# A change to a kernel

A Trainium2 kernel in Tile. Each change is traced through the code before it is run; then its result is given, and at the end why.

## The inputs

From the reference program:

~~~python
kernel_name = 'mk_macaron_d1_jaxref_r4_4761e6'
_drawn_inputs = setup_inputs
def setup_inputs(seed: int=0):
    np.random.seed(seed)
    _w = jnp.asarray
    def _L0_attn_setup():
        import jax, jax.numpy as jnp
        import numpy as np
        H = 256
        B_SZ = 4
        L = 512
        key = jax.random.key(seed)
        ks = jax.random.split(key, 7)
        s_in = 1.0 / np.sqrt(H)
        x = jax.random.normal(ks[0], (B_SZ, L, H), dtype=jnp.float32)
        W_proj = jax.random.uniform(ks[1], (4 * H, H), minval=-s_in, maxval=s_in, dtype=jnp.float32)
        W_delta = jax.random.uniform(ks[2], (H, H), minval=-s_in, maxval=s_in, dtype=jnp.float32)
        b_delta = jax.random.uniform(ks[3], (H,), minval=-s_in, maxval=s_in, dtype=jnp.float32)
        A = 0.02 * jax.random.normal(ks[4], (1, 1, H), dtype=jnp.float32)
        Bp = 0.02 * jax.random.normal(ks[5], (1, H, 1), dtype=jnp.float32)
        D = jnp.ones((1,), dtype=jnp.float32)
        return {'x': x, 'W_proj': W_proj, 'A': A, 'Bp': Bp, 'D': D, 'W_delta': W_delta, 'b_delta': b_delta}
    _L0_attn_in = _L0_attn_setup()
    def _L0_ffn_setup():
        import math
        import jax, jax.numpy as jnp
        import numpy as np
        CAPACITY_FACTOR = 1.25
        key = jax.random.key(seed)
        ks = jax.random.split(key, 5)
        B, S, H, F, E = (4, 1024, 256, 256, 32)
        scale_in = 1.0 / math.sqrt(H)
        scale_mid = 1.0 / math.sqrt(F)
        return {'x': jax.random.normal(ks[0], (B, S, H), dtype=jnp.float32), 'w_router': jax.random.normal(ks[1], (H, E), dtype=jnp.float32) * scale_in, 'w_gate': jax.random.normal(ks[2], (E, H, F), dtype=jnp.float32) * scale_in, 'w_up': jax.random.normal(ks[3], (E, H, F), dtype=jnp.float32) * scale_in, 'w_down': jax.random.normal(ks[4], (E, F, H), dtype=jnp.float32) * scale_mid}
    _L0_ffn_in = _L0_ffn_setup()
    _d = {'L0_attn_x': _L0_attn_in['x'], 'L0_attn_W_proj': _L0_attn_in['W_proj'], 'L0_attn_A': _L0_attn_in['A'], 'L0_attn_Bp': _L0_attn_in['Bp'], 'L0_attn_D': _L0_attn_in['D'], 'L0_attn_W_delta': _L0_attn_in['W_delta'], 'L0_attn_b_delta': _L0_attn_in['b_delta'], 'L0_ffn_w_router': _L0_ffn_in['w_router'], 'L0_ffn_w_gate': _L0_ffn_in['w_gate'], 'L0_ffn_w_up': _L0_ffn_in['w_up'], 'L0_ffn_w_down': _L0_ffn_in['w_down']}
    _x0 = _d['L0_attn_x']
    _d['L0_attn_x'] = jax.random.normal(jax.random.fold_in(jax.random.key(seed), 1), (8, 2048, 256), dtype=_x0.dtype)
    del _x0
    return _d
def setup_inputs(seed=0):
    import zlib
    import numpy as np
    out = dict(_drawn_inputs(seed))
    spreads = {}
    factors = {}
    for name, (base, spread) in spreads.items():
        noise = np.random.default_rng([zlib.crc32(name.encode()), seed]).standard_normal(out[name].shape)
        drawn = base * np.exp(spread * noise) if base else spread * noise
        out[name] = jnp.asarray(drawn.astype(out[name].dtype))
    for name, factor in factors.items():
        out[name] = (out[name] * factor).astype(out[name].dtype)
    return out
~~~

## The kernel

This version passes the check below. Parts that the changes do not touch are left out, as marked.

~~~python
from collections import deque
from contextlib import ExitStack, nullcontext
import concourse.bass as bass
import concourse.tile as tile
from concourse import mybir
from concourse.masks import make_identity
from concourse._compat import with_exitstack
F32 = mybir.dt.float32
F32R = mybir.dt.float32r
F16 = mybir.dt.float16
I32 = mybir.dt.int32
AF = mybir.ActivationFunctionType
ALU = mybir.AluOpType
AX = mybir.AxisListType
PSUM = bass.MemoryType.PSUM
DRAM = bass.MemoryType.DRAM
P = 128
H = 256
E = 32
C = 640
NCH = C // P
T = 16384
# ... lines 23 to 25 left out
G = 8
W1 = H + 5
W3 = H + 4
# ... lines 29 to 31 left out
FG = 5
# ... lines 33 to 37 left out
N_LAST = 1
# ... lines 39 to 42 left out
RS_TURNS = 2
GATE = 2
POS_TURNS = 4
LEAD = 2
AG = (4, 4) + (8,) * 15
MAN = {"A": ["DVE"]}
# ... lines 49 to 56 stand in the diff
LO_B = (0, 1)
LO_S = (1, 2)
EPS = 1e-5
LO_POOL = (0, 1, 2)
AHEAD = 5
LOADS = 3
CX = 14
VD = 1
CT = 7
HL = 8
X2 = 2
CU = 3
# ... lines 69 to 78 left out
def macaron_kernel(ctx, tc, x, wproj, A, Bp, D, wdelta, bdelta, wrouter, wgate, wup, wdown, out):
    nc = tc.nc
    xf = x.rearrange("b s h -> (b s) h")
    of = out.rearrange("b s h -> (b s) h")
    dram = ctx.enter_context(tc.tile_pool(name="dram", bufs=1, space=DRAM))
    Z1 = dram.tile([TS + E * C, W1], F32, name="Z1")
    Z3 = dram.tile([E * C, W3], F32, name="Z3")
    cp = ctx.enter_context(tc.tile_pool(name="const", bufs=1))
    ident = cp.tile([P, P], F32, name="ident")
# ... lines 88 to 92 left out
    tri = cp.tile([P, P], F16, name="tri")
    nc.vector.memset(tri, 1.0)
    nc.gpsimd.affine_select(out=tri, in_=tri, pattern=[[1, P]], compare_op=ALU.is_gt, fill=0.0, base=0,
                            channel_multiplier=-1)
    rev = cp.tile([P, E], F32, name="rev")
    nc.gpsimd.iota(rev, pattern=[[-1, E]], base=E, channel_multiplier=0, allow_small_or_imprecise_dtypes=True)
    toki = cp.tile([P, NT], I32, name="toki")
    nc.gpsimd.iota(toki, pattern=[[P, NT]], base=0, channel_multiplier=1)
    counts = [cp.tile([P, E], F16, name=f"counts{i}") for i in range(2)]
    trE = cp.tile([E, E], F32, name="trE")
    nc.vector.memset(trE, 1.0)
    nc.gpsimd.affine_select(out=trE, in_=trE, pattern=[[1, E]], compare_op=ALU.is_ge, fill=0.0, base=0,
                            channel_multiplier=-1)
    oneE = cp.tile([E, 1], F32, name="oneE")
    nc.vector.memset(oneE, 1.0)
# ... lines 108 to 113 stand in the diff
    ep = early.enter_context(tc.tile_pool(name="early", bufs=1))
    fill = ep.tile([P, FG, W1], F32, name="fill")
    nc.vector.memset(fill, 0.0)
    nc.vector.memset(fill.bitcast(I32)[:, :, W1 - 1 :], int(NONE))
    tric = ep.tile([P, P], F16, name="tric")
    nc.vector.tensor_tensor(tric, ones16, tri, ALU.subtract)
    tokf = ep.tile([P, NT], F32, name="tokf")
    nc.gpsimd.iota(tokf, pattern=[[P, NT]], base=0, channel_multiplier=1, allow_small_or_imprecise_dtypes=True)
    p5 = ep.tile([P, 1], F32, name="p5")
    nc.gpsimd.iota(p5, pattern=[[0, 1]], base=0, channel_multiplier=FG, allow_small_or_imprecise_dtypes=True)
# ... lines 124 to 129 stand in the diff
    re4 = ep.tile([P, 2], F32, name="re4")
    nc.vector.tensor_copy(re4, pi)
    nc.vector.tensor_tensor(re4[:, 1:2], re4[:, 1:2], re4[:, 0:1], ALU.subtract)
    nc.vector.tensor_scalar(re4[:, 1:2], re4[:, 1:2], C / 4.0, float(TS), ALU.mult, ALU.add)
    eid = cp.tile([1, NLB + NLS], I32, name="eid")
    rof = cp.tile([1, NLB + NLS], I32, name="rof")
    kcnt = cp.tile([1, 2], I32, name="kcnt")
    WfH = cp.tile([P, 2, H], F32R, name="WfH")
    WfL = cp.tile([P, 2, H], F32R, name="WfL")
    WrH = cp.tile([P, 2, H], F32R, name="WrH")
    WrL = cp.tile([P, 2, H], F32R, name="WrL")
    Wc = cp.tile([P, 2, H], F32, name="Wc")
    WcT = cp.tile([P, 2, H], F32, name="WcT")
    wrc = cp.tile([P, 2, E], F32, name="wrc")
    A1 = cp.tile([P, 2], F32, name="A1")
    B1 = cp.tile([P, 2], F32, name="B1")
# ... lines 146 to 149 left out
    with tc.tile_pool(name="wp0", bufs=1) as wp, tc.tile_pool(name="wps0", bufs=1, space=PSUM) as wps:
# ... lines 151 to 159 left out
    def man(phase):
        return tc.manual_schedule(engines={getattr(mybir.EngineType, e) for e in MAN[phase]}) if phase in MAN else nullcontext()
    def apart(group, ins):
        tc.declare_no_dep(ins.ins, group=group, reason="every token has one slot, every slot at most one token")
# ... lines 164 to 194 left out
    def rstd(pool, v, n, scale=1.0):
        d = pool.tile([P, n], F32, tag="rs_d", name="rs_d")
        r = pool.tile([P, n], F32, tag="rs_r", name="rs_r")
        nc.scalar.activation(d, v, AF.Ln, scale=scale)
        nc.scalar.activation(d, d, AF.Exp, scale=-0.5)
        for _ in range(RS_TURNS):
# ... lines 201 to 246 left out
        first = j0 == 0
# ... lines 248 to 276 left out
    def route_slot(pool, ps_pos, oh, q, n, stride, base, dropped):
        ex = pool.tile([P, n, E], F32, tag="rt_p", name="rt_p", bufs=2)
        po = pool.tile([P, n], F32, tag="rt_po", name="rt_po")
        c1 = pool.tile([P, n], F32, tag="rt_c1", name="rt_c1")
        slot = pool.tile([P, n], I32, tag="rt_sl", name="rt_sl")
# ... lines 282 to 285 left out
        nc.vector.scalar_tensor_tensor(q, q, -float(stride), po, ALU.mult, ALU.add)
        yield
        if dropped is None:
            nc.vector.tensor_scalar(c1, po, float(C), NONE, ALU.is_ge, ALU.mult)
            yield
        else:
            nc.vector.scalar_tensor_tensor(c1, dropped, -float(base), q, ALU.add, ALU.subtract)
            yield
            nc.vector.scalar_tensor_tensor(c1, po, float(C), c1, ALU.is_ge, ALU.mult)
            yield
        nc.vector.scalar_tensor_tensor(slot, q, float(base), c1, ALU.add, ALU.add)
        yield
        return slot
    def scatter(group, out_, idx, in_, bound):
        ins = nc.gpsimd.indirect_dma_start(
            out=out_, out_offset=bass.IndirectOffsetOnAxis(ap=idx, axis=0), in_=in_, in_offset=None,
            bounds_check=bound, oob_is_err=False)
        apart(group, ins)
        return ins.ins.name
    def router(pool, psum, tag, xT, lg, nb, copied, on_act=False):
        pl = psum.tile([P, 512], F32, tag=tag, name="plg")
        for k in range(2):
            for g in range(4):
                nc.tensor.matmul(pl[E * g : E * (g + 1), : nb * P], lhsT=wrc[:, k, :],
                                 rhs=xT[:, k, :, g * P : (g + 1) * P], start=(k == 0), stop=(k == 1),
                                 tile_position=(0, E * g))
        lT = pool.tile([P, nb * P], F32, tag="lT", name="lT")
        nc.scalar.copy(lT, pl[:, : nb * P])
        if copied:
            nc.tensor.transpose(pl[:, P : 2 * P], lT, ident)
            (nc.scalar.copy if on_act else nc.vector.tensor_copy)(lg.rearrange("p g e -> p (g e)"), pl[:, P : 2 * P])
            return
        for h in range(nb):
            nc.tensor.transpose(lg[:, 4 * h : 4 * h + 4, :].rearrange("p g e -> p (g e)"), lT[:, h * P : (h + 1) * P],
                                ident)
    mp = early.enter_context(tc.tile_pool(name="mp", bufs=1))
# ... lines 322 to 332 left out
    def mixer_weights(wps):
# ... lines 334 to 342 left out
        def transposed(dst, src):
            for k in range(2):
                pt = wps.tile([P, 512], F32, tag="pt", name="pt")
                for m in range(2):
                    nc.tensor.transpose(pt[:, m * P : (m + 1) * P], src[:, m, k * P : (k + 1) * P], ident)
                nc.vector.tensor_copy(dst[:, k, :], pt[:, :H])
        def split(hi, lo, src):
            nc.scalar.copy(hi, src)
            nc.vector.tensor_tensor(lo, src, hi, ALU.subtract)
# ... lines 352 to 357 left out
        wf = mp.tile([P, 2, H], F32, name="wf")
        for k in range(2):
            pt = wps.tile([P, 512], F32, tag="pt", name="pf")
            for m in range(2):
                nc.tensor.matmul(pt[:, :H], lhsT=wpj[:, m, k * P : (k + 1) * P], rhs=wdT[:, m, :],
# ... lines 363 to 388 stand in the diff
            tc.add_manual_dep(ins.ins, name, sync, reason=reason)
    gix = ep.tile([P, E], I32, name="gix")
    rix = ep.tile([P, 1], I32, name="rix")
    def fill_indices(psum, total):
# ... lines 393 to 399 stand in the diff
        nc.vector.tensor_copy(ex4, m16.unsqueeze(2).to_broadcast([P, E, 4]))
        pq = psum.tile([P, 512], F32, tag="pt", name="pq")
        nc.tensor.matmul(pq[:, 0:1], lhsT=tot4.rearrange("p e r -> p (e r)"), rhs=oneE[0:1, :], start=True, stop=True)
        nc.tensor.matmul(pq[:, 1:2], lhsT=ex4.rearrange("p e r -> p (e r)"), rhs=ones16[:, 0:1], start=True, stop=True)
        nc.vector.tensor_tensor(t4[:, 0:1], pq[:, 0:1], re4[:, 0:1], ALU.add)
# ... lines 405 to 410 stand in the diff
            bounds_check=bound, oob_is_err=False)
        for group in ("z1", "x1", "fill"):
            tc.declare_no_dep(ins.ins, group=group, reason="rows that no token has")
# ... lines 414 to 443 stand in the diff
            tc.tile_pool(name="app", bufs=2, space=PSUM) as app:
        groups = [(sum(AG[:i]), n) for i, n in enumerate(AG)]
        xins, mids = {}, {}
        def a_load(i):
            j0, n = groups[i]
            xin = xins[i] = a4.tile([P, G, H], F32, tag="xin", name="xin")
            for h in range(0, n, 4):
                r0 = (j0 + h) * P
                nc.sync.dma_start(xin[:, h : h + 4, :], xf[r0 : r0 + 4 * P, :].rearrange("(g p) c -> p g c", p=P))
        def a_bn(i):
            j0, n = groups[i]
            st = a2.tile([P, n, 6], F32, tag="st", name="st")
            lg = app.tile([P, n, E], F32, tag="lg", name="lg", bufs=3)
            mids[i] = [st, lg]
            xin = xins[i]
            xT = a2.tile([P, 2, n // 4, 512], F32, tag="xT", name="xT", bufs=2)
            for h in range(n // 4):
                for k in range(2):
                    pt = apt.tile([P, 512], F32, tag="pt", name="pt")
# ... lines 463 to 470 left out
        posA = app.tile([P, G, E], F32, name="posA", bufs=1)
# ... lines 472 to 488 left out
            stage = a4.tile([P, G, W1], F32, tag="stage", name="stage", bufs=5)
# ... lines 490 to 501 left out
        def a_route(i):
            j0, n = groups[i]
            _, lg, r, tail, stage = mids.pop(i)
# ... lines 505 to 508 left out
            for _ in range(POS_TURNS):
                yield
            gates = gate()
            steps = route_slot(a2, posA[:, :n, :], oh, q, n, C, TS + E * C, tokf[:, j0 : j0 + n])
            for k in range(99):
                try:
                    next(steps)
                except StopIteration as end:
                    slot = end.value
                    break
                if k >= GATE:
                    next(gates, None)
                yield
            for _ in gates:
                yield
            ahead(posA, oh, n, False)
            for g in range(n):
                sent.append(scatter("z1", Z1, slot[:, g : g + 1], stage[:, g, :], TS + E * C - 1))
        NA = len(groups)
        for i in range(LEAD):
            a_load(i)
        for i in range(NA + 2):
            if i + LEAD < NA:
                a_load(i + LEAD)
            by_turns(*[f(i - d) for d, f in ((2, a_route), (1, a_stat), (0, a_bn)) if 0 <= i - d < NA])
            if i == 2:
                mixer_loads()
        fill_indices(apt, posA[:, 0, :])
# ... lines 537 to 666 stand in the diff
    tc.add_manual_dep(table.ins, last["silu"].ins.name, order, reason="table set after the last silu")
    with man("C"), tc.tile_pool(name="ct", bufs=CT) as ct, tc.tile_pool(name="cu", bufs=CU) as cu, \
            tc.tile_pool(name="c2", bufs=3) as c2, tc.tile_pool(name="cx", bufs=CX) as cx, \
            tc.tile_pool(name="ptr", bufs=2, space=PSUM) as ptr, tc.tile_pool(name="pz", bufs=2, space=PSUM) as pz, \
            tc.tile_pool(name="pyr", bufs=1, space=PSUM) as pyr, tc.tile_pool(name="pgm", bufs=1, space=PSUM) as pgm, \
            tc.tile_pool(name="pms", bufs=1, space=PSUM) as pms:
# ... lines 673 to 682 left out
        def combine(q):
            xb = cx.tile([P, 4, W3], F32, tag="xb", name="xb")
            xq[q] = xb
            ins = nc.sync.dma_start(xb[:, :, : H + 1],
                                    Z1[q * 512 : (q + 1) * 512, : H + 1].rearrange("(g p) c -> p g c", p=P))
            behind(ins, sent1, "tokens' rows")
        def normed(q):
            xb = xq[q]
            b, qb = q // QB, q % QB
            if qb == 0:
                bat[b] = (c2.tile([P, 2, 2, QB], F32, tag="S", name="S"),
                          [pgm.tile([P, 512], F32, tag=f"gm{m}", name="gm") for m in range(2)])
            S, gm = bat[b]
            if q % 2 == 0:
                v = c2.tile([P, G], F32, tag="v1", name="v1")
                for h in range(2):
                    cv = nc.vector.tensor_copy(v[:, 4 * h : 4 * h + 4], xq[q + h][:, :, H])
                    if VD and q >= VD:
                        tc.add_manual_dep(cv.ins, los[q - VD], order, reason="not ahead of the rows that are in")
# ... lines 702 to 705 left out
                hl = cu.tile([P, 2, H], F32R, tag="hl", name="hl", bufs=HL)
# ... lines 707 to 774 left out
        def scanned(q):
# ... lines 776 to 778 left out
            for m in range(2):
# ... lines 780 to 789 left out
                if q == 0 and m == 0:
                    tc.add_manual_dep(ab.ins, table.ins.name, order, reason="exp and ln of one table set")
# ... lines 792 to 813 left out
                cs = cu.tile([P, 512], F32, tag=f"cs{m}", name="cs", bufs=2)
# ... lines 815 to 853 left out
        def group(q):
            ns = NQ - N_SINGLE
            return (q // 2, q % 2, 2) if q < ns else (ns // 2 + q - ns, 0, 1)
        def top(q0, gi, nb):
            n = 4 * nb
            st, ms = stq.pop(gi), msq.pop(gi)
            s, r, _ = alone(stats(c2, st, n))
# ... lines 861 to 863 left out
            oh, q, _ = alone(route_top(c2, ms, pos, r, tail, q0 * 4, n,
                                    nc.vector if q0 >= NQ - N_RT else nc.gpsimd))
            mid[gi] = (pos, tail, a, b_, oh, q)
        def slots(q0, gi, nb):
            pos, tail, a, b_, oh, q = mid[gi]
            mid[gi] += (alone(route_slot(c2, pos, oh, q, 4 * nb, C, E * C, None)),)
        def rows(q):
            gi, at, _ = group(q)
            ms, tail, a, b_, oh, _, slot = mid[gi]
            xb = xq.pop(q)
            def affine(g):
                i = at * 4 + g
                if q >= NQ - N_DRAIN:
                    nc.scalar.activation(xb[:, g, :H], xb[:, g, :H], AF.Identity, bias=b_[:, i : i + 1],
                                         scale=a[:, i : i + 1])
                else:
                    nc.gpsimd.tensor_scalar(xb[:, g, :H], xb[:, g, :H], a[:, i : i + 1], b_[:, i : i + 1],
                                            ALU.mult, ALU.add)
            def close():
                nc.gpsimd.tensor_copy(xb[:, :, H : H + 3], tail[:, at * 4 : at * 4 + 4, :])
                nc.gpsimd.tensor_copy(xb.bitcast(I32)[:, :, W3 - 1], toki[:, q * 4 : q * 4 + 4])
                nc.sync.dma_start(of[q * 512 : (q + 1) * 512, :].rearrange("(g p) w -> p g w", p=P), xb[:, :, :H])
            def put(g):
                i = at * 4 + g
                sent3.append(scatter("z3", Z3, slot[:, i : i + 1], xb[:, g, :], E * C - 1))
            work.append(lambda: (affine(0), affine(1)))
            work.append(lambda: (affine(2), affine(3), close()))
            work.append(lambda: (put(0), put(1)))
            work.append(lambda: (put(2), put(3)))
        done = {"t": 0, "l": 0, "r": 0}
        def late(i, what, lag, stage):
            while done[what] < NQ:
                q = done[what]
                gi, _, n = group(q)
                if i - (q + n - 1) < lag:
                    break
                stage(q, gi, n)
                done[what] += n
        for i in range(-AHEAD - LOADS, NQ + LAGS[2] + 2):
# ... lines 903 to 905 left out
            for what in order_:
# ... lines 907 to 924 left out
    with ExitStack() as fs:
        lp = fs.enter_context(tc.tile_pool(name="lst", bufs=1))
        fw = fs.enter_context(tc.tile_pool(name="fw", bufs=1))
        raw = [[fw.tile([P, 2, H], F32, name=f"fraw{i}_{m}") for m in range(3)] for i in range(4)]
        wsp = [[[fw.tile([P, 2, H], F32R, name=f"fw{i}_{m}_{v}") for v in range(2)] for m in range(3)]
               for i in range(3)]
        with tc.tile_pool(name="lps", bufs=1, space=PSUM) as lps:
            ps = lps.tile([P, 512], F32, name="ps")
            cnt = lp.tile([E, 1], F32, name="cnt")
# ... lines 934 to 955 left out
            po = lps.tile([P, 512], F32, name="po")
# ... lines 957 to 970 left out
        fp = fs.enter_context(tc.tile_pool(name="fp", bufs=1))
        gbs = [fp.tile([P, NCH, W3], F32, name=f"fgb{i}") for i in range(3)]
        gts = [fp.tile([P, 2, W3], F32, name=f"fg{i}") for i in range(GB)]
        xns = [fp.tile([P, H], F32, name=f"fxn{i}") for i in range(6)]
        xhl = [[fp.tile([P, 2, 384], F32R, name=f"fx{i}_{v}") for v in range(2)] for i in range(2)]
        hhl = [[fp.tile([P, 2, 384], F32R, name=f"fh{i}_{v}") for v in range(2)] for i in range(2)]
        sgs = [fp.tile([P, 512], F32, name=f"fs{i}") for i in range(2)]
        hfs = [fp.tile([P, 512], F32, name=f"fhf{i}") for i in range(2)]
        ysts = [fp.tile([P, 3, H], F32, name=f"fy{i}") for i in range(3)]
        fps = fs.enter_context(tc.tile_pool(name="fps", bufs=1, space=PSUM))
        pxs = [fps.tile([P, 512], F32, name=f"fpx{i}") for i in range(2)]
        pgs = [fps.tile([P, 512], F32, name=f"fpg{i}") for i in range(4)]
        pys = [fps.tile([P, 2, H], F32, name=f"fpy{i}") for i in range(2)]
        turn = {"xn": 0, "py": 0, "y": 0}
        def ring(what, of_):
            turn[what] += 1
            return of_[turn[what] % len(of_)]
# ... lines 988 to 1128 left out
        tc.add_manual_dep(table.ins, last["exp"].ins.name, order, reason="table set after the last exp")
# ... lines 1130 to 1143 left out
def kernel(**inputs):
# ... lines 1145 to 1151 left out
    for name in _INS:
        a = _np.ascontiguousarray(inputs[name])
        arrays[f"in_{name}_dram"] = a
        args.append(nc.dram_tensor(f"in_{name}_dram", a.shape, _mybir.dt.from_np(a.dtype), kind="ExternalInput").ap())
    for i, (shape, dtype) in enumerate(_OUTS):
        dt = _mybir.dt.from_np(_np.dtype(dtype))
        args.append(nc.dram_tensor(f"out_{i}_dram", shape, dt, kind="ExternalOutput").ap())
# ... lines 1159 to 1162 left out
~~~

## The check

Each version is built for the chip and then run in the instruction-level simulator with its race detector on. The run must end, and the outputs must be finite and agree with the reference within bounds. A version can fail by a data race, a semaphore race, a deadlock, NaN or inf, wrong values, a read of memory that it has not written, or a refusal by the build. The simulator fills memory that was never written with NaN and refuses most reads of bytes that still belong to an earlier tile. Tile gives a tile its slot at its first write; tiles of one tag take their slots in the order in which the code first writes them, while other ready work may be reordered; a deadlock over slots is found when the kernel is built. The race detector takes semaphore waits and drains, with what follows from them, as order. Queue order serves between TensorE's matmuls and transposes, except in the row-tile case below; on another engine it does not order a compute instruction's write after an earlier compute instruction's read, whatever the distance. It also counts as data races, when nothing orders them, two engines on one PSUM bank and 32-partition quadrant, reads included; two matmuls from different row tiles of one tiling mode into one bank and quadrant; and two Pool instructions in which different Q7 cores both read or both write the same 16 partitions, the cores being counted from each operand's start partition. A wait on an engine's compute instruction covers its earlier compute instructions. Most reads of SBUF or PSUM bytes last written under another tensor's name are refused, padding included.

## Change 1, to the kernel above

~~~diff
--- before.py
+++ after.py
@@ -49,8 +49,12 @@
 DC_DVE = (0,)
 DC_POOL = ()
 GB = 6
-GTB = 9
-FILLS = 3
+GTB = 4
+RAWB = 2
+GR = 4
+FOUR = 4 * P
+AHEAD_X = 2
+AHEAD_W = 1
 TS = -(-T // FG) * FG
 NONE = float(1 << 20)
 LO_W = (0, 1)
@@ -108,6 +112,7 @@
     iotaU = cp.tile([P, NLS], F32, name="iotaU")
     nc.gpsimd.iota(iotaU, pattern=[[1, NLS]], base=0, channel_multiplier=0,
                    allow_small_or_imprecise_dtypes=True)
+    eord = cp.tile([1, 2 * E + 1], I32, name="eord")
     zero1 = cp.tile([P, 1], F32, name="zero1")
     nc.vector.memset(zero1, 0.0)
     early = ExitStack()
@@ -124,6 +129,25 @@
     gid = ep.tile([P, E], F32, name="gid")
     nc.gpsimd.iota(gid, pattern=[[C // FG, E]], base=TS // FG + (1 << 20), channel_multiplier=1,
                    allow_small_or_imprecise_dtypes=True)
+    trL = ep.tile([E, E], F32, name="trL")
+    nc.vector.memset(trL, 1.0)
+    nc.gpsimd.affine_select(out=trL, in_=trL, pattern=[[1, E]], compare_op=ALU.is_gt, fill=0.0, base=0,
+                            channel_multiplier=-1)
+    trG = ep.tile([E, E], F32, name="trG")
+    nc.vector.memset(trG, 1.0)
+    nc.gpsimd.affine_select(out=trG, in_=trG, pattern=[[-1, E]], compare_op=ALU.is_gt, fill=0.0, base=0,
+                            channel_multiplier=1)
+    ecol = ep.tile([E, 2], F32, name="ecol")
+    nc.gpsimd.iota(ecol[:, 0:1], pattern=[[0, 1]], base=0, channel_multiplier=1, allow_small_or_imprecise_dtypes=True)
+    nc.gpsimd.iota(ecol[:, 1:2], pattern=[[0, 1]], base=TS, channel_multiplier=C, allow_small_or_imprecise_dtypes=True)
+    gcol = ep.tile([E, P], F32, name="gcol")
+    nc.gpsimd.iota(gcol, pattern=[[1, P]], base=TS // FG, channel_multiplier=C // FG,
+                   allow_small_or_imprecise_dtypes=True)
+    ones_p = ep.tile([E, P], F32, name="ones_p")
+    nc.vector.memset(ones_p, 1.0)
+    first = ep.tile([E, 1], F32, name="first")
+    nc.vector.memset(first, 0.0)
+    nc.vector.memset(first[0:1, :], 1.0)
     pi = ep.tile([P, 2], I32, name="pi")
     nc.gpsimd.iota(pi, pattern=[[0, 2]], base=0, channel_multiplier=1)
     nc.vector.tensor_scalar(pi[:, 0:1], pi[:, 0:1], 3, None, ALU.bitwise_and)
@@ -363,26 +387,9 @@
                                  start=(m == 0), stop=(m == 1))
             nc.vector.tensor_copy(wf[:, k, :], pt[:, :H])
         split(WfH, WfL, wf)
-    wrp = early.enter_context(tc.tile_pool(name="wr", bufs=4))
-    wsp = early.enter_context(tc.tile_pool(name="ws", bufs=2))
-    wsp_of, last = {}, {}
-    own, loads, sent, sent1, sent3 = {}, {}, [], [], []
+    last = {}
+    own, sent, sent1, sent3 = {}, [], [], []
     order = mybir.DependencyInfo(mybir.DependencyClass.NoSync, mybir.DependencyReason.DATA)
-    def weights(e):
-        ws = []
-        for m, src in enumerate((wgate, wup, wdown)):
-            raw = wrp.tile([P, 2, H], F32, tag="raw", name="raw")
-            ins = nc.sync.dma_start(raw, src[e].rearrange("(k p) f -> p k f", p=P))
-            if e > 0:
-                tc.add_manual_dep(ins.ins, loads[2 * e - 1].name, order, reason="no transfer ahead of the rows")
-            hi = wsp.tile([P, 2, H], F32R, tag=f"whi{m}", name="whi")
-            lo = wsp.tile([P, 2, H], F32R, tag=f"wlo{m}", name="wlo")
-            nc.scalar.copy(hi, raw)
-            ins = (nc.gpsimd if m in LO_W and e > 0 else nc.vector).tensor_tensor(lo, raw, hi, ALU.subtract)
-            if m in LO_W and e > 0:
-                last["lo"] = ins.ins.name
-            ws.append((hi, lo))
-        wsp_of[e] = ws
     sync = mybir.DependencyInfo(mybir.DependencyClass.Sync, mybir.DependencyReason.DATA)
     def behind(ins, names, reason):
         for name in names:
@@ -393,7 +400,7 @@
         m16 = ep.tile([P, E], F16, name="m16")
         t4 = ep.tile([P, 2], F32, name="t4")
         nc.vector.tensor_scalar(m16, total, p5, None, ALU.is_le)
-        nc.vector.scalar_tensor_tensor(gix, m16, -NONE, gid, ALU.mult, ALU.add)
+        nc.vector.scalar_tensor_tensor(gix[:, 0:1], m16[:, 0:1], -NONE, gid[:, 0:1], ALU.mult, ALU.add)
         tot4 = ep.tile([1, E, 4], F32, name="tot4")
         nc.vector.tensor_copy(tot4, total[0:1, :].unsqueeze(2).to_broadcast([1, E, 4]))
         ex4 = ep.tile([P, E, 4], F16, name="ex4")
@@ -405,6 +412,35 @@
         nc.vector.scalar_tensor_tensor(t4[:, 1:2], pq[:, 1:2], float(FG), t4[:, 0:1], ALU.mult, ALU.add)
         nc.vector.tensor_scalar(t4[:, 1:2], t4[:, 1:2], float(C), NONE, ALU.is_ge, ALU.mult)
         nc.vector.scalar_tensor_tensor(rix, t4[:, 0:1], re4[:, 1:2], t4[:, 1:2], ALU.add, ALU.add)
+    def expert_order(psum, total):
+        tot = ep.tile([1, E], F32, name="tot")
+        cnt = ep.tile([E, 1], F32, name="cntA")
+        five = ep.tile([E, 1], F32, name="five")
+        at = ep.tile([E, 2], F32, name="at")
+        onehot = ep.tile([E, E], F32, name="onehot")
+        cntp = ep.tile([E, P], F32, name="cntp")
+        far = ep.tile([P, E], F16, name="far")
+        nc.vector.tensor_copy(tot, total[0:1, :])
+        po = psum.tile([P, 512], F32, tag="pt", name="po")
+        nc.tensor.matmul(po[:E, 0:1], lhsT=tot, rhs=oneE[0:1, :], start=True, stop=True)
+        nc.vector.scalar_tensor_tensor(five, po[:E, 0:1], float(FOUR), first, ALU.is_gt, ALU.max)
+        nc.vector.tensor_scalar(cntp, ones_p, po[:E, 0:1], None, ALU.mult)
+        nc.tensor.matmul(po[:E, 8:9], lhsT=trL, rhs=five, start=True, stop=True)
+        nc.tensor.matmul(po[:E, 9:10], lhsT=trG, rhs=five, start=True, stop=True)
+        nc.tensor.matmul(po[:1, 10:11], lhsT=oneE, rhs=five, start=True, stop=True)
+        nc.vector.tensor_tensor(at[:, 0:1], po[:E, 9:10], ecol[:, 0:1], ALU.add)
+        nc.vector.tensor_tensor(at[:, 1:2], po[:E, 8:9], at[:, 0:1], ALU.subtract)
+        nc.vector.scalar_tensor_tensor(at[:, 0:1], at[:, 1:2], five, at[:, 0:1], ALU.mult, ALU.add)
+        nc.vector.tensor_scalar(onehot, iotaU[:E, :E], at[:, 0:1], None, ALU.is_equal)
+        pr = psum.tile([P, 512], F32, tag="pt", name="pr")
+        for j in range(2):
+            nc.tensor.matmul(pr[:1, j * E : (j + 1) * E], lhsT=ecol[:, j : j + 1], rhs=onehot, start=True, stop=True)
+        nc.tensor.matmul(pr[:, 128:160], lhsT=cntp, rhs=onehot, start=True, stop=True)
+        nc.tensor.matmul(pr[:, 160:192], lhsT=gcol, rhs=onehot, start=True, stop=True)
+        nc.vector.tensor_copy(eord[:, : 2 * E], pr[:1, : 2 * E])
+        nc.vector.tensor_copy(eord[:, 2 * E :], po[:1, 10:11])
+        nc.vector.tensor_scalar(far, pr[:, 128:160], p5, None, ALU.is_gt)
+        nc.vector.scalar_tensor_tensor(gix[:, 1:], far[:, 1:], NONE, pr[:, 161:192], ALU.mult, ALU.add)
     def fill_rows(out_, idx, in_, bound, key):
         ins = nc.gpsimd.indirect_dma_start(
             out=out_, out_offset=bass.IndirectOffsetOnAxis(ap=idx, axis=0), in_=in_, in_offset=None,
@@ -414,30 +450,39 @@
         tc.add_to_no_dep_group("fill", ins.ins)
         own[key] = ins.ins
         return ins.ins
-    def fill_expert(e):
-        ins = fill_rows(Z1.rearrange("(g n) w -> g (n w)", n=FG), gix[:, e : e + 1],
-                  fill.rearrange("p n w -> p (n w)"), (TS + E * C) // FG - 1, e)
-        if 0 < e < FILLS:
-            tc.add_manual_dep(ins, last["xn"], sync, reason="no transfer ahead of its need")
-        if e >= FILLS:
-            tc.add_manual_dep(ins, last["lo"], order, reason="no transfer ahead of its need")
-    units = [(e, c0, n) for e in range(E) for c0, n in ((0, 3), (3, 2))]
-    state = {}
-    gtp = early.enter_context(tc.tile_pool(name="gt", bufs=GTB))
-    def load(i):
-        e, c0, n = units[i]
-        gt = gtp.tile([P, 3, W1], F32, tag="gt", name="gt")
-        r0 = TS + e * C + c0 * P
-        ins = nc.sync.dma_start(gt[:, :n, :], Z1[r0 : r0 + n * P, :].rearrange("(c p) w -> p c w", p=P))
-        tc.declare_no_dep(ins.ins, group="x1", reason="rows of slots and rows of tokens")
-        tc.declare_no_dep(ins.ins, group="fill", keep=[own[e], own["rows"]],
-                          reason="rows of other experts")
-        tc.add_to_no_dep_group("x1", ins.ins)
-        for key in (e, "rows"):
-            tc.add_manual_dep(ins.ins, own[key].name, sync, reason="slots without a token")
-        behind(ins, sent, "slots with a token")
-        state[i] = [gt]
-        loads[i] = ins.ins
+    def fill_expert(u):
+        fill_rows(Z1.rearrange("(g n) w -> g (n w)", n=FG), gix[:, u : u + 1], fill.rearrange("p n w -> p (n w)"),
+                  (TS + E * C) // FG - 1, u)
+    gtp = early.enter_context(tc.tile_pool(name="gt", bufs=1))
+    gts = [gtp.tile([P, NCH, W1], F32, name=f"gt{i}") for i in range(GTB)]
+    raws = [[gtp.tile([P, 2, H], F32, name=f"raw{i}_{m}") for m in range(3)] for i in range(RAWB)]
+    wsps = [[[gtp.tile([P, 2, H], F32R, name=f"ws{i}_{m}_{v}") for v in range(2)] for m in range(3)] for i in range(2)]
+    def place(j, u, most):
+        if u == 0:
+            return (0, TS)[j]
+        return nc.values_load(eord[0:1, j * E + u : j * E + u + 1], engines=[mybir.EngineType.SP], min_val=(0, TS)[j],
+                              max_val=most, skip_runtime_bounds_check_because="a permutation of the experts")
+    def weights_load(u):
+        ev = place(0, u, E - 1)
+        for m, src in enumerate((wgate, wup, wdown)):
+            nc.sync.dma_start(raws[u % RAWB][m], src[bass.ds(ev, 1)].rearrange("a (k p) f -> p (a k) f", p=P))
+    def weights_split(u):
+        for m in range(3):
+            hi, lo = wsps[u % 2][m]
+            raw = raws[u % RAWB][m]
+            nc.scalar.copy(hi, raw)
+            (nc.gpsimd if m in LO_W and u > 0 else nc.vector).tensor_tensor(lo, raw, hi, ALU.subtract)
+    def rows_load(u, parts):
+        rv = place(1, u, TS + (E - 1) * C)
+        for g0, c0, n in parts:
+            ins = nc.sync.dma_start(gts[u % GTB][:, g0 : g0 + n, :],
+                                    Z1[bass.ds(rv + c0 * P, n * P), :].rearrange("(c p) w -> p c w", p=P))
+            tc.declare_no_dep(ins.ins, group="x1", reason="rows of slots and rows of tokens")
+            tc.declare_no_dep(ins.ins, group="fill", keep=[own[u], own["rows"]], reason="rows of other experts")
+            tc.add_to_no_dep_group("x1", ins.ins)
+            for key in (u, "rows"):
+                tc.add_manual_dep(ins.ins, own[key].name, sync, reason="slots without a token")
+            behind(ins, sent, "slots with a token")
     nc.scalar.preload_act_table_set("natural_log_exp_and_others")
     with man("A"), tc.tile_pool(name="a4", bufs=4) as a4, tc.tile_pool(name="a2", bufs=3) as a2, \
             tc.tile_pool(name="apt", bufs=2, space=PSUM) as apt, tc.tile_pool(name="apl", bufs=2, space=PSUM) as apl, \
@@ -537,130 +582,166 @@
         with tc.high_priority():
             fill_rows(Z1, rix, fill[:, 0, :], TS + E * C - 1, "rows")
             fill_expert(0)
-        load(0)
-        load(1)
+        rows_load(0, ((0, 0, 2), (2, 2, 3)))
+        weights_load(0)
+        expert_order(apt, posA[:, 0, :])
         with tc.issue_after(last["act"].ins):
             mixer_weights(apt)
-            weights(0)
+            weights_split(0)
     def experts():
-        with man("B"), tc.tile_pool(name="xe", bufs=2) as xep, \
-                tc.tile_pool(name="px", bufs=2, space=PSUM) as px, tc.tile_pool(name="pg", bufs=4, space=PSUM) as pg, \
-                tc.tile_pool(name="py", bufs=2, space=PSUM) as py:
+        with man("B"), ExitStack() as bs:
+            xe = bs.enter_context(tc.tile_pool(name="xe", bufs=1))
+            xns = [xe.tile([P, H], F32, name=f"xn{i}") for i in range(6)]
+            xhl = [[xe.tile([P, 2, 384], F32R, name=f"x{i}_{v}") for v in range(2)] for i in range(2)]
+            hhl = [[xe.tile([P, 2, 384], F32R, name=f"h{i}_{v}") for v in range(2)] for i in range(2)]
+            sgs = [xe.tile([P, 512], F32, name=f"sg{i}") for i in range(2)]
+            hfs = [xe.tile([P, 512], F32, name=f"hf{i}") for i in range(2)]
+            ysts = [xe.tile([P, 3, H + 1], F32, name=f"yst{i}") for i in range(3)]
+            sts = [xe.tile([P, 3, 6], F32, name=f"bst{i}") for i in range(2)]
+            dvs = [xe.tile([P, 2, 3], F32, name=f"bdv{i}") for i in range(2)]
+            ags = [xe.tile([P, 3, 2], F32, name=f"bag{i}") for i in range(2)]
+            bp = bs.enter_context(tc.tile_pool(name="bp", bufs=1, space=PSUM))
+            pxs = [bp.tile([P, 512], F32, name=f"px{i}") for i in range(2)]
+            pgs = [bp.tile([P, 512], F32, name=f"pgu{i}") for i in range(4)]
+            pys = [bp.tile([P, 2, H], F32, name=f"pyt{i}") for i in range(2)]
+            turn = {"xn": 0, "py": 0, "y": 0, "pg": 0}
             view = Z3.rearrange("(n p) w -> p n w", p=P)
-            def init(i):
-                e, c0, n = units[i]
-                ins = nc.sync.dma_start(view[:, e * NCH + c0 : e * NCH + c0 + n, :],
-                                        fill[:, 0:1, 1:].to_broadcast([P, n, W3]))
-                tc.add_manual_dep(ins.ins, loads[i].name, order, reason="no transfer ahead of the rows of its unit")
-            def front(i):
-                e, c0, n = units[i]
-                nn = n * P
-                gt = state[i][0]
-                pxs = [px.tile([P, 512], F32, tag="px", name="px") for _ in range(2)]
-                for c in range(n):
-                    xn = xep.tile([P, H], F32, tag="xn", name="xn", bufs=6)
+            def ring(what, of_):
+                turn[what] += 1
+                return of_[turn[what] % len(of_)]
+            def init(u):
+                nc.sync.dma_start(view[:, u * NCH : (u + 1) * NCH, :], fill[:, 0:1, 1:].to_broadcast([P, NCH, W3]))
+            def front(i, cs):
+                gt, n = gts[i // 2 % GTB], len(cs)
+                xh, xl = xhl[i % 2]
+                px = [pxs[i % 2][:, k * 256 : k * 256 + 256] for k in range(2)] if n == 2 else pxs
+                for j, c in enumerate(cs):
+                    xn = ring("xn", xns)
                     r, nb = gt[:, c, H + 1 : H + 2], gt[:, c, H + 2 : H + 3]
-                    if i == 0 and c > 0:
-                        (nc.vector, nc.gpsimd)[c - 1].tensor_scalar(xn, gt[:, c, :H], r, nb, ALU.mult, ALU.add)
+                    if i == 0 and j > 0:
+                        nc.vector.tensor_scalar(xn, gt[:, c, :H], r, nb, ALU.mult, ALU.add)
                     else:
-                        ins = nc.scalar.activation(xn, gt[:, c, :H], AF.Identity, bias=nb, scale=r)
-                        last["xn"] = ins.ins.name
+                        nc.scalar.activation(xn, gt[:, c, :H], AF.Identity, bias=nb, scale=r)
                     for k in range(2):
-                        nc.tensor.transpose(pxs[k][:, c * P : (c + 1) * P], xn[:, k * P : (k + 1) * P], ident)
-                xh = xep.tile([P, 2, 384], F32R, tag="xh", name="xh")
-                xl = xep.tile([P, 2, 384], F32R, tag="xl", name="xl")
-                for k in range(2):
-                    nc.scalar.copy(xh[:, k, :nn], pxs[k][:, :nn])
-                    nc.vector.tensor_tensor(xl[:, k, :nn], pxs[k][:, :nn], xh[:, k, :nn], ALU.subtract)
-                state[i] += [xh, xl]
-            def gateup(i):
-                e, c0, n = units[i]
-                nn = n * P
-                _, xh, xl = state[i]
-                ws = wsp_of[e]
-                hh = xep.tile([P, 2, 384], F32R, tag="hh", name="hh")
-                hl = xep.tile([P, 2, 384], F32R, tag="hl", name="hl")
-                for f in range(2):
-                    fs = slice(f * P, (f + 1) * P)
-                    pgu = []
+                        nc.tensor.transpose(px[k][:, j * P : (j + 1) * P], xn[:, k * P : (k + 1) * P], ident)
+                if n == 2:
+                    px = pxs[i % 2].rearrange("p (k n) -> p k n", k=2)
+                    nc.scalar.copy(xh[:, :, : 2 * P], px)
+                    nc.vector.tensor_tensor(xl[:, :, : 2 * P], px, xh[:, :, : 2 * P], ALU.subtract)
+                else:
+                    for k in range(2):
+                        nc.scalar.copy(xh[:, k, :], pxs[k][:, : n * P])
+                        nc.vector.tensor_tensor(xl[:, k, :], pxs[k][:, : n * P], xh[:, k, :], ALU.subtract)
+            def product(out_, ws, xh, xl, f):
+                j = 0
+                for w_, x_ in ((ws[0], xh), (ws[1], xh), (ws[0], xl)):
+                    for k in range(2):
+                        nc.tensor.matmul(out_, lhsT=w_[:, k, f * P : (f + 1) * P], rhs=x_[:, k, :], start=(j == 0),
+                                         stop=(j == 5))
+                        j += 1
+            def gated(hh, hl, sg, hf, pg):
+                last["silu"] = nc.scalar.activation(sg, pg[0], AF.Silu)
+                nc.vector.tensor_tensor(hf, pg[1], sg, ALU.mult)
+                nc.scalar.copy(hh, hf)
+                nc.vector.tensor_tensor(hl, hf, hh, ALU.subtract)
+            def gateup(i, cs):
+                nn = len(cs) * P
+                ws = wsps[i // 2 % 2]
+                xh, xl = (x[:, :, :nn] for x in xhl[i % 2])
+                hh, hl = (x[:, :, :nn] for x in hhl[i % 2])
+                if len(cs) == 2:
+                    pg = [p.rearrange("p (f n) -> p f n", f=2) for p in ring("pg", (pgs[:2], pgs[2:]))]
                     for m in range(2):
-                        pp = pg.tile([P, 512], F32, tag="pg", name="pgu")
-                        j = 0
-                        for wi, xi in ((0, xh), (1, xh), (0, xl)):
-                            for k in range(2):
-                                nc.tensor.matmul(pp[:, :nn], lhsT=ws[m][wi][:, k, fs], rhs=xi[:, k, :nn],
-                                                 start=(j == 0), stop=(j == 5))
-                                j += 1
-                        pgu.append(pp)
-                    sg = xep.tile([P, 384], F32, tag="sg", name="sg")
-                    last["silu"] = nc.scalar.activation(sg[:, :nn], pgu[0][:, :nn], AF.Silu)
-                    hf = xep.tile([P, 384], F32, tag="hf", name="hf")
-                    nc.vector.tensor_tensor(hf[:, :nn], pgu[1][:, :nn], sg[:, :nn], ALU.mult)
-                    nc.scalar.copy(hh[:, f, :nn], hf[:, :nn])
-                    nc.vector.tensor_tensor(hl[:, f, :nn], hf[:, :nn], hh[:, f, :nn], ALU.subtract)
-                state[i] += [hh, hl]
-            def down(i):
-                e, c0, n = units[i]
-                nn = n * P
-                gt, _, _, hh, hl = state.pop(i)
-                wd_ = wsp_of[e][2]
-                yst = xep.tile([P, 3, H + 1], F32, tag="yst", name="yst", bufs=3)
-                st = xep.tile([P, 3, 6], F32, tag="st", name="st")
-                dv = xep.tile([P, 2, 3], F32, tag="dv", name="dv")
-                ag = xep.tile([P, 3, 2], F32, tag="ag", name="ag")
-                def send(c):
-                    sent1.append(scatter("x1", Z1[:T, :], gt.bitcast(I32)[:, c, W1 - 1 : W1], yst[:, c, :], T - 1))
-                def finish(c0, c1):
-                    d, v, sc = dv[:, 0, c0:c1], dv[:, 1, c0:c1], st[:, c0:c1, :]
+                        for f in range(2):
+                            product(pg[m][:, f, :], ws[m], xh, xl, f)
+                    sg, hf = (x[i % 2].rearrange("p (f n) -> p f n", f=2) for x in (sgs, hfs))
+                    gated(hh, hl, sg, hf, pg)
+                else:
+                    for f in range(2):
+                        pg = [p[:, :nn] for p in ring("pg", (pgs[:2], pgs[2:]))]
+                        for m in range(2):
+                            product(pg[m], ws[m], xh, xl, f)
+                        gated(hh[:, f, :], hl[:, f, :], sgs[f][:, :nn], hfs[f][:, :nn], pg)
+            def down(i, cs):
+                gt, n = gts[i // 2 % GTB], len(cs)
+                hh, hl = hhl[i % 2]
+                wh, wl = wsps[i // 2 % 2][2]
+                yst, st, dv, ag = ring("y", ysts), sts[i % 2], dvs[i % 2], ags[i % 2]
+                def send(j):
+                    sent1.append(scatter("x1", Z1[:T, :], gt.bitcast(I32)[:, cs[j], W1 - 1 : W1], yst[:, j, :], T - 1))
+                for p0 in range(0, n, 2):
+                    pp = ring("py", pys)
+                    jj = range(p0, min(p0 + 2, n))
+                    for j in jj:
+                        q = 0
+                        for h_, w_ in ((hh, wh), (hh, wl), (hl, wh)):
+                            for f in range(2):
+                                nc.tensor.matmul(pp[:, j - p0, :], lhsT=h_[:, f, j * P : (j + 1) * P], rhs=w_[:, f, :],
+                                                 start=(q == 0), stop=(q == 5))
+                                q += 1
+                    for j in jj:
+                        c = cs[j]
+                        nc.vector.scalar_tensor_tensor(yst[:, j, :H], pp[:, j - p0, :], gt[:, c, H + 3 : H + 4],
+                                                       gt[:, c, :H], ALU.mult, ALU.add)
+                        nc.vector.bn_stats(st[:, j, :], yst[:, j, :H])
+                    if i >= 2 * E - N_LAST:
+                        with tc.high_priority():
+                            for j in jj:
+                                nc.vector.bn_aggr(ag[:, j, :], st[:, j, :])
+                                nc.vector.tensor_scalar(yst[:, j, H : H + 1], ag[:, j, 1:2], EPS, None, ALU.add)
+                                send(j)
+                if i < 2 * E - N_LAST:
+                    d, v, sc = dv[:, 0, :n], dv[:, 1, :n], st[:, :n, :]
                     nc.vector.tensor_tensor(d, sc[:, :, 1], sc[:, :, 4], ALU.subtract)
                     nc.vector.tensor_tensor(v, sc[:, :, 2], sc[:, :, 5], ALU.add)
                     nc.vector.scalar_tensor_tensor(d, d, H / 4.0, d, ALU.mult, ALU.mult)
                     nc.vector.tensor_tensor(v, v, d, ALU.add)
-                    nc.vector.tensor_scalar(yst[:, c0:c1, H], v, 1.0 / H, EPS, ALU.mult, ALU.add)
-                    for c in range(c0, c1):
-                        send(c)
-                for p0 in range(0, n, 2):
-                    pp = py.tile([P, 2, H], F32, tag="py", name="pyt")
-                    cc = range(p0, min(p0 + 2, n))
-                    for c in cc:
-                        cs = slice(c * P, (c + 1) * P)
-                        j = 0
-                        for hx, wi in ((hh, 0), (hh, 1), (hl, 0)):
-                            for f in range(2):
-                                nc.tensor.matmul(pp[:, c - p0, :], lhsT=hx[:, f, cs], rhs=wd_[wi][:, f, :],
-                                                 start=(j == 0), stop=(j == 5))
-                                j += 1
-                    for c in cc:
-                        nc.vector.scalar_tensor_tensor(yst[:, c, :H], pp[:, c - p0, :], gt[:, c, H + 3 : H + 4],
-                                                       gt[:, c, :H], ALU.mult, ALU.add)
-                        nc.vector.bn_stats(st[:, c, :], yst[:, c, :H])
-                    if i >= len(units) - N_LAST:
-                        with tc.high_priority():
-                            for c in cc:
-                                nc.vector.bn_aggr(ag[:, c, :], st[:, c, :])
-                                nc.vector.tensor_scalar(yst[:, c, H : H + 1], ag[:, c, 1:2], EPS, None, ALU.add)
-                                send(c)
-                if i < len(units) - N_LAST:
-                    finish(0, n)
-            N = len(units)
-            front(0)
-            for e in range(1, FILLS):
-                fill_expert(e)
-            for i in range(N + 1):
-                if i + 2 < N:
-                    load(i + 2)
-                if i < N:
-                    init(i)
-                if i % 2 == 0 and i // 2 + 1 < E:
-                    weights(i // 2 + 1)
-                if i % 2 == 0 and i // 2 + FILLS < E:
-                    fill_expert(i // 2 + FILLS)
-                if i + 1 < N:
-                    front(i + 1)
-                if i < N:
-                    gateup(i)
-                if i >= 1:
-                    down(i - 1)
+                    nc.vector.tensor_scalar(yst[:, :n, H], v, 1.0 / H, EPS, ALU.mult, ALU.add)
+                    for j in range(n):
+                        send(j)
+            def cut(i, five):
+                u, h = i // 2, i % 2
+                if u % GR == GR - 1:
+                    return ((0, 1, 2) if five else (0, 1), (3, 4))[h]
+                return ((0, 1), (2, 3, 4) if five else (2, 3))[h]
+            def group(g, five):
+                for i in range(2 * GR * g, 2 * GR * (g + 1)):
+                    u = i // 2
+                    if i % 2 == 0:
+                        if u + AHEAD_X < E:
+                            if five:
+                                parts = ((0, 0, 5),)
+                            else:
+                                parts = ((0, 0, 2), (3, 2, 2)) if (u + AHEAD_X) % GR == GR - 1 else ((0, 0, 4),)
+                            rows_load(u + AHEAD_X, parts)
+                        if u + AHEAD_W < E:
+                            weights_load(u + AHEAD_W)
+                        init(u)
+                    if i + 1 < 2 * E:
+                        front(i + 1, cut(i + 1, five) if (i + 1) % (2 * GR) else (0, 1))
+                    gateup(i, cut(i, five))
+                    if i > 0:
+                        down(i - 1, cut(i - 1, five) if i % (2 * GR) else (3, 4))
+                    if i % 2 == 0 and u + 1 < E:
+                        weights_split(u + 1)
+            front(0, (0, 1))
+            for u in range(1, min(GR + AHEAD_X, E)):
+                fill_expert(u)
+            for u in range(1, AHEAD_X):
+                rows_load(u, ((0, 0, 5),))
+            for u in range(1, AHEAD_W):
+                weights_load(u)
+            fives = nc.values_load(eord[0:1, 2 * E : 2 * E + 1], min_val=1, max_val=E,
+                                   skip_runtime_bounds_check_because="every expert is counted at most once")
+            group(0, True)
+            for g in range(1, E // GR):
+                for u in range(g * GR + AHEAD_X, min((g + 1) * GR + AHEAD_X, E)):
+                    fill_expert(u)
+                with tc.If(fives > g * GR) as some:
+                    group(g, True)
+                with some.Else():
+                    group(g, False)
+            down(2 * E - 1, (3, 4))
     experts()
     early.close()
     table = nc.scalar.preload_act_table_set("natural_log_exp_and_others")
~~~

### Trace

1. The hunks, in order.
 - Constants: `GTB = 4`, `RAWB`, `GR = 4`, `FOUR = 512`, `AHEAD_X = 2` and `AHEAD_W = 1`; `FILLS` goes.
 - `eord`, [1, 65] I32, in `cp`.
 - `trL`, `trG`, `ecol`, `gcol`, `ones_p` and `first` in `ep`.
 - The pools `wr` and `ws`, `weights(e)`, `wsp_of` and `loads` go.
 - `fill_indices` writes column 0 of `gix` only.
 - `expert_order` uses two `pt` PSUM tiles and writes `eord` and `gix[:, 1:]`.
 - `gts`, `raws` and `wsps` become fixed tiles; loads take dynamic addresses.
 - The end of phase A is re-ordered. `experts()` gets fixed tiles, eight PSUM tiles, and `tc.If`/`Else` per four experts.

2. Is the order a permutation? `trL` keeps 1 where column j > partition p, so `po[:E, 8:9]` at e counts the fives before e. `trG` keeps p > j, so column 9 counts the fives after e. `at0 = after + e` is (all fives) + (non-fives before e) for a non-five. For a five, `at1*five + at0` gives the fives before e. `first` forces expert 0 to be a five, so its position is 0, which agrees with `place` returning `(0, TS)[j]` for u = 0. Closed.

3. Are the matmul shapes and values right? `ecol[:, j:j+1]` is [32, 1] and `onehot` [32, 32], giving [1, 32] at `pr[:1, j*32 ...]`. `cntp` and `gcol`, [32, 128], give [128, 32] at columns 128 and 160. `gcol` is 3277 + 128e + p, since TS = 16385 and FG = 5. The largest value is 3277 + 3968 + 127 = 7372, and Z1 has 36865/5 = 7373 groups. The row base is at most 16385 + 31*640 = 36225. All are integers far below 2^24. `onehot` reads `iotaU[:E, :E]`; NLS is in lines left out, so its width cannot be confirmed here.

4. Is the `gix` rule unchanged? The old column is `gid - NONE` where count <= 5p, with 2^20 already in `gid`; otherwise the index is out of bounds and skipped. The new one adds NONE where count > 5p. These are the same set. Column 0 comes from `fill_indices` and columns 1..31 from `pr[:, 161:192]` with `far[:, 1:]`, both 31 wide. `fill_expert(0)` reads column 0; `fill_expert(u)` for u >= 1 is traced after `expert_order`. Both writers are present.

5. PSUM in `expert_order`: the K = 1 and K = 32 matmuls all start at partition 0, so they use one row tile. Each is a complete group with `start=True, stop=True`. The Trainium skill's PSUM page says that `first_mm` clears bits and not data, so column 0 of `po` survives the later matmuls in its bank. VectorE reads between the PE writes are serialized within the tensor. Every VectorE instruction here has at most one PSUM tensor: `five` has `first` in SBUF, `at` has `ecol` or `at`, and `gix` has `far`. The scalar `po[:E, 0:1]` is a pointer scalar and does not count.

6. Can slots deadlock in tag `pt`, with two buffers? First writes go `pq`, `po`, `pr`, then the mixer's. `po` is held until `eord[:, 2*E:]` is copied, while `pr` takes `pq`'s slot, whose last VectorE read was in `fill_indices`. The manual VectorE order has that read earlier. The mixer tile comes after all `po` reads in code order. No cycle.

7. Space. `gtp` is 4*5220 + 12288 + 24576 = 57744 bytes. The removed pools were 8192 + 24576 + 9*3132 = 60956. The new `ep` tiles add roughly 2.3 KiB and `eord` 260 bytes, below the 3212 saved. `xe` grows by about 2 KiB through `sgs` and `hfs`; that phase no longer holds A's `stage` of five 8352-byte slots or its `xin` of four 8192-byte slots. PSUM in `bp` is 2 + 4 + 2 = 8 banks.

8. First trips. `front(0, (0, 1))` reads chunks loaded by `rows_load(0, ((0,0,2),(2,2,3)))`. Fills 1..5 are then traced, and expert 1 is loaded. At i = 0 expert 2 goes to `gts[2]`, weights 1 to `raws[1]`, `front(1, (2,3,4))` and `gateup(0)` run, and `weights_split(1)` fills `wsps[1]`. At i = 2, `weights_split(2)` fills `wsps[0]` after `down(1)`, the last reader of expert 0's weights. At u = 2, `rows_load(4)` reuses `gts[0]` after `down(1)`. These are tracked tile accesses.

9. Is every `own[u]` set before its load? Group 0 loads up to expert 5, and fills 1..5 exist. Group 1 traces fills 6..9 before its `If` and loads 6..9. The last group fills 30 and 31 and loads just those, by `u + AHEAD_X < E`. Closed.

10. Can a boundary between a five and a four group read an unwritten chunk? Positions sort fives first, so a five group always follows a five group. Experts with u % 4 of 0 or 1 are loaded by the preceding group. If that is five, all chunks are in, and a four group reads (0, 1), (2, 3). If it is four, chunks 0..3 are in. Experts with u % 4 of 2 and 3 are loaded in their own group. For u % 4 = 3 in a four group, the parts `(0,0,2),(3,2,2)` put chunks 2 and 3 at positions 3 and 4, which `cut` returns as `(3, 4)`. The first and last units of a group have the same cut in either mode: `(0, 1)` and `(3, 4)`. This closes the crossings through `front(i + 1)` and `down(i - 1)`.

11. Does skipping chunk 4 lose tokens? An expert outside the fives has at most 512 tokens, and a group is four only when `fives > g * GR` is false. Every slot of a five-chunk load is written by tokens, by the group fill or by the `rows` fill. Each rows load waits for `own[u]`, `own["rows"]` and all of `sent`.

12. Do the ring counters disagree between branches? `turn` runs on through both traces, but `xn`, `pys` and `pgs` are written before use within a unit. `xhl`, `hhl`, `gts` and `wsps`, the live state at a boundary, go by i or u. An outstanding scatter from `ysts` remains a tracked read against a later write.

13. Packed PSUM: with n = 2, `pg[m][:, f, :]` puts two accumulation groups in one bank, at columns 0..255 and 256..511. A start for f = 1 inside f = 0's chain would break it. `product` issues all six matmuls of f = 0 first, and TensorE completes matmuls in program order per the Trainium skill's TensorE page. The two `px` halves hold transposes, which do not accumulate. `sg` and `hf` are [P, 2, 256] views of 512 columns.

14. Dynamic addresses: `src[bass.ds(ev, 1)]` merges `(a k)` with strides 65536 = 2 * 32768. The row slice ends at most at 36225 + 640 = 36865, the size of Z1. `eord` is written by two VectorE copies, 64 + 1 elements, before any `values_load`. The x1 scatter stays within rows below T while the loads read from TS upward, so the no-dependency declaration holds for the real bytes.

15. Later waits: `behind(ins, sent1, ...)` now names scatters in both branches, and `last["silu"]` is the one in the last `Else`. The scatters are real producers on whichever path runs. How the builder lowers a wait on an untaken branch is not visible. Z3's `init(u)` is in both branches, so all 32 blocks of 640 rows are covered.

16. Weighing: no printed line leads to a fault. The riskiest new access is the rows load across a group boundary with the earlier group's layout; the sorted order and `cut` returning the same first and last unit close it. Left uncertain are waits on branch instructions and the width of `iotaU`. The forecast is a pass.

Verdict before the run: it passes the check (chance of passing: 72 in 100).

### Result

The version failed with a data race.

~~~text
RaceCondition: Single-core race (core 0)
READ(gt0_170) without proper synchronization with prior op WRITE(gt0_170) that updates DMAHW3_49 to 128, but this READ only waited on DMAHW3_49 >= 112. The prior op is SDMA packets on HWDGE queue of SP (qSPDynamicHW) engines 0,1,2,3,4,5,6,7,8,9,10,11,12,13,14,15 (#59 on engine 0).
Prior Instruction I-3245 :  SP DMACopy wait:S[DVE_49]>=763 out=[dt.float32@gt0_170_set:[[1305, 128], [261, 5], [1, 261]], R64[SP_bcreg0_lo:SP_bcreg0_hi]] in=[dt.float32@Z1_57_set:R[SP_tmp_37840][[261, 128], [33408, 5], [1, 261]], R64[SP_bcreg0_lo:SP_bcreg0_hi]] queue=qSPDynamicHW mode=Copy oob_is_err=True cce_op=AluOpType.bypass single_packet=False ant_dge_precooked=True  update:S[DMAHW3_49]+=16
Current Instruction I-3075 :  PL DMACopy wait:S[DVE_49]>=760 out=[dt.float32@Z1_57_set:[[261, 16384], [1, 261]]] in=[dt.float32@yst1_2901_set:[[771, 128], [1, 257]], dt.int32@gt0_170_set+260:[[1305, 128], [1, 1]], R[Pool_val_16383_3073]] queue=qPoolDynamic mode=Copy oob_is_err=False cce_op=AluOpType.bypass single_packet=False ant_dge_precooked=False  update:S[DMASW2_49]+=16
~~~

## Trying a fix

The message has `I-3245`, the load of expert 4 into `gts[0]`, waiting only for `DVE_49` >= 763. `I-3075` is `down(0)`'s first scatter: source `yst1`, offsets at `gt0` element 260, chunk 0's `W1 - 1` column. It needs the older load, but the new one (128) may overwrite that column first. `apart` puts the scatter in `x1`, and `rows_load` declares no dependency on `x1`; that was meant for Z1 rows but also drops the pair's ordering on `gt`. Previously the pool's slot release supplied it; the change's fixed `gts` set the fault off, so step 8's "tracked tile accesses" is false here. The repair must keep scatters off `gts`. Copying indices into `yst` on VectorE, outside `x1`, mends every `send` and avoids naming scatters across `If` branches.

~~~diff
--- before.py
+++ after.py
@@ -597,5 +597,5 @@
             sgs = [xe.tile([P, 512], F32, name=f"sg{i}") for i in range(2)]
             hfs = [xe.tile([P, 512], F32, name=f"hf{i}") for i in range(2)]
-            ysts = [xe.tile([P, 3, H + 1], F32, name=f"yst{i}") for i in range(3)]
+            ysts = [xe.tile([P, 3, H + 2], F32, name=f"yst{i}") for i in range(3)]
             sts = [xe.tile([P, 3, 6], F32, name=f"bst{i}") for i in range(2)]
             dvs = [xe.tile([P, 2, 3], F32, name=f"bdv{i}") for i in range(2)]
@@ -668,6 +668,8 @@
                 wh, wl = wsps[i // 2 % 2][2]
                 yst, st, dv, ag = ring("y", ysts), sts[i % 2], dvs[i % 2], ags[i % 2]
+                nc.vector.tensor_copy(yst.bitcast(I32)[:, :n, H + 1], gt.bitcast(I32)[:, cs[0] : cs[0] + n, W1 - 1])
                 def send(j):
-                    sent1.append(scatter("x1", Z1[:T, :], gt.bitcast(I32)[:, cs[j], W1 - 1 : W1], yst[:, j, :], T - 1))
+                    sent1.append(scatter("x1", Z1[:T, :], yst.bitcast(I32)[:, j, H + 1 : H + 2], yst[:, j, : H + 1],
+                                         T - 1))
                 for p0 in range(0, n, 2):
                     pp = ring("py", pys)
~~~

The load now waits for a VectorE read of the index column, and the scatter reads only `yst`, whose next write waits for it. Every `cs` is consecutive, so one copy serves a unit; the indices, up to 2^20, are exact in fp32. The scatter still sends 257 columns. Three tiles grow by 12 bytes per partition each. The chief risk is a second fault hidden later, in the `If` branches or their waits. Chance of passing: 77 in 100.

The patched version passed the check.

The run confirms that reuse of `gts` lacked an order against the scatter's index read; the patched version was not run on a chip. The patch cures the fault: VectorE's copy is a tracked reader of `gts`, and the scatter reads `yst` alone. A load still need not wait for the `x1` scatters of the rows that its tile held before. The patch adds one VectorE copy per unit and one column to each of the three `ysts`. Keeping scatters off `gts` was not the only repair: a dependency of each load on the scatters that read its tile before would order the pair too, at the price of that wait. The message does not say which transfer the count 112 belongs to. No other printed place needs mending.

## Why change 1 failed

A no-dependency declaration works on a pair of instructions, so it drops every tracked edge between them that `keep` does not hold, not just the one over the rows that its reason names. Before the change the `gt` pool's release, which depends on all accessors of a tile, held a slot until its scatters were done.

A chip is exposed too: the Trainium skill's big-picture page calls unsynced concurrent access to the same memory a real hazard, and a later expert's token indices could steer an earlier expert's rows.

The trace in hindsight. Step 8 met the very reuse and assumed that tile tracking covers it. Its trace order is right, but tracing order orders nothing between SP and Pool once the edge is declared away.

Step 14 then examined the declaration for Z1 alone: "holds for the real bytes". Those rows are indeed disjoint, but the two instructions also shared `gts`. The printed lines showed it: the load declares `group="x1"` and joins it with `add_to_no_dep_group("x1", ins.ins)`, its `keep` list stands only on the `fill` declaration, and `send` took its index from `gt` under `"x1"`. Step 1 noted that `gts` become fixed tiles, and no step asked which wait went with the slots.

Step 16's sentence that no printed line leads to a fault is therefore false, and its choice of the group-boundary layout as the riskiest access was misplaced; the ordinary reuse inside group 0 already failed. The branch waits that it left uncertain caused no failure in the patched version.

To carry over. When pool slots become fixed tiles, check every no-dependency declaration on the instructions that write or read them against all operands the two instructions share, index operands included, because the slot release may have been the only order left.
